# A change to a kernel

A Trainium2 kernel in raw Bass. Each change is traced through the code before it is run; then its result is given, and at the end why.

## The inputs

From the reference program:

~~~python
kernel_name = 'mk_perceiver_d2_seqx_r8_c82c2b'
~~~

The reference program's inputs, by name, type and shape:

~~~text
x: float32 [128, 32, 128]
ctx_768: float32 [128, 257, 96]
L0_xattn_Wq: float32 [128, 1024]
L0_xattn_Wk: float32 [96, 1024]
L0_xattn_Wv: float32 [96, 1024]
L0_xattn_Wo: float32 [1024, 128]
L0_xattn_bo: float32 [128]
L0_attn_Wq: float32 [128, 16, 64]
L0_attn_Wk: float32 [128, 16, 64]
L0_attn_Wv: float32 [128, 16, 64]
L0_attn_Wo: float32 [16, 64, 128]
L0_attn_proj: float32 [64, 64]
L0_attn_W1: float32 [128, 512]
L0_attn_b1: float32 [512]
L0_attn_W2: float32 [512, 128]
L0_attn_b2: float32 [128]
L0_attn_ln1_g: float32 [128]
L0_attn_ln1_b: float32 [128]
L0_attn_ln2_g: float32 [128]
L0_attn_ln2_b: float32 [128]
L0_ffn_gate_w: float32 [8, 128]
L0_ffn_w1: float32 [8, 128, 128]
L0_ffn_b1: float32 [8, 128]
L0_ffn_w2: float32 [8, 128, 128]
L0_ffn_b2: float32 [8, 128]
L0_ffn_w3: float32 [8, 128, 128]
L0_ffn_b3: float32 [8, 128]
L0_ffn_sw1: float32 [256, 128]
L0_ffn_sw2: float32 [256, 128]
L0_ffn_sw3: float32 [128, 256]
L1_xattn_q_w: float32 [128, 128]
L1_xattn_q_b: float32 [128]
L1_xattn_kv_w: float32 [96, 256]
L1_xattn_kv_b: float32 [256]
L1_xattn_proj_w: float32 [128, 128]
L1_xattn_proj_b: float32 [128]
L1_attn_Wq: float32 [128, 128]
L1_attn_Wk: float32 [128, 128]
L1_attn_Wv: float32 [128, 128]
L1_attn_Wo: float32 [128, 128]
L1_attn_bo: float32 [128]
L1_ffn_gate_w: float32 [32, 128]
L1_ffn_expert_gate: float32 [32, 64, 128]
L1_ffn_expert_up: float32 [32, 64, 128]
L1_ffn_expert_down: float32 [32, 128, 64]
L1_ffn_shared_gate_w: float32 [64, 128]
L1_ffn_shared_up_w: float32 [64, 128]
L1_ffn_shared_down_w: float32 [128, 64]
~~~

## The kernel

This version passes the check below. Parts that the changes do not touch are left out, as marked.

~~~python
from contextlib import ExitStack
import numpy as np
import concourse.bass as bass
from concourse import mybir
F32 = mybir.dt.float32
F32R = mybir.dt.float32r
ACT = mybir.ActivationFunctionType
ALU = mybir.AluOpType
AX = mybir.AxisListType
B, N, D = 128, 32, 128
P = 128
T = B * N // P
# ... lines 13 to 20 left out
EPS_LN = 1e-5
# ... lines 22 to 24 left out
E0, E1 = 8, 32
I1 = 64
def at(ap, t):
    return ap[:, bass.ds(t, 1), :].rearrange("p t n -> p (t n)")
class Chain:
    def __init__(self, eng, sem, per_tile):
        self.eng, self.sem, self.per, self.base, self.n = eng, sem, per_tile, 0, 0
    def tile(self, t):
        self.base, self.n = t * self.per, 0
# ... lines 34 to 42 left out
        sb = lambda n, s: ctx.enter_context(nc.sbuf_tensor(n, s, F32))
        self.x = sb("x", [P, T, D])
        self.stats = sb("stats", [P, T, 6])
        self.mean = sb("mean", [P, T])
        self.half = sb("half", [P, 5, T])
        self.var_eps = sb("var_eps", [P, T])
        self.std = sb("std", [P, T])
        self.rstd = sb("rstd", [P, T])
        self.ident = sb("ident", [P, P])
        self.sems = []
        self.ps = ctx.enter_context(nc.psum_tensor("ps", [P, 8, 512], F32))
    def sem(self, name):
        self.sems.append(self.nc.alloc_semaphore(name))
        return self.sems[-1]
# ... lines 57 to 60 left out
def add_to_x_and_count(nc, k, chain, t, psum, bias, xs=None):
    xt = at(k.x, t)
    chain.done(nc.vector.tensor_tensor(xt, psum, xt, ALU.add))
    chain.done(nc.vector.tensor_tensor(xt, xt, bias, ALU.add))
    nc.vector.nop(nofuse=True)
# ... lines 66 to 81 left out
def rstd_act(nc, k, act, ln):
    act.wait_ge(ln, 3)
    nc.scalar.activation(k.std[:, :], k.var_eps[:, :], ACT.Sqrt).then_inc(ln, 1)
def normalise(nc, k, out, t):
    return nc.vector.tensor_scalar(out, at(k.x, t), k.mean[:, bass.ds(t, 1)], k.rstd[:, bass.ds(t, 1)],
                                   ALU.subtract, ALU.mult)
def split(nc, dve, hi, lo, src, count, n):
    nc.vector.tensor_copy(hi, src).then_inc(count, 1)
    dve.wait_ge(count, n + 1)
    return nc.vector.tensor_tensor(lo, src, hi.bitcast(F32), ALU.subtract)
def product(nc, out, left, right):
    nc.tensor.matmul(out, left[0], right[0], start=True, stop=False)
    nc.tensor.matmul(out, left[0], right[1], start=False, stop=False)
    return nc.tensor.matmul(out, left[1], right[0], start=False, stop=True)
# ... lines 96 to 98 left out
        sb = lambda n, s: ctx.enter_context(nc.sbuf_tensor(f"{name}_{n}", s, F32))
        sem = lambda n: k.sem(f"{name}_{n}")
# ... lines 101 to 104 left out
        w_in = sem("w_in")
        ps = k.ps
# ... lines 107 to 194 left out
        xn = sb("xn", [P, D])
        xnT = sb("xnT", [P, P])
# ... lines 197 to 206 left out
        S_B, T_B, A_B, O_B = 0, 4, 6, 7
        ln, xn_ok, xt_mm, xt_sb = sem("ln"), sem("xn_ok"), sem("xt_mm"), sem("xt_sb")
# ... lines 209 to 211 left out
        out_mm, x_ok, steps, last_ok = sem("out_mm"), sem("x_ok"), sem("steps"), sem("last_ok")
# ... lines 213 to 215 left out
        block = ctx.enter_context(nc.Block())
# ... lines 217 to 358 left out
            def turned(t):
                dve.wait_ge(xt_mm, t + 1)
                nc.vector.tensor_copy(xnT[:, :], ps[:, T_B + 1, 0:P]).then_inc(xt_sb, 1)
# ... lines 362 to 367 left out
            def inverse(u, b):
                dve.wait_ge(exp_ok, 4 * u + 4)
                nc.vector.reciprocal(rden[:, b, :], den[:, b, :]).then_inc(rd_ok, 1)
# ... lines 371 to 420 left out
            def moved(v, b, j):
                act.wait_ge(o_mm, v + 1)
                nc.scalar.copy(oT[:, j, :, b, :], ps[:, O_B, 0:NQ * P].rearrange("c (h n) -> c h n", n=N)
                               ).then_inc(o_sb, 1)
# ... lines 425 to 451 left out
            def tile(t, j, fills, first=False, x_after=True, last=False):
                for b in range(SEQ):
                    normal(4 * t + b, b, j)
                    if b == 0 and not first:
                        spread_last(t - 1, 1 - j)
# ... lines 457 to 461 left out
def stage_heads(nc, k, w, ctx_t, ctx_l, last_mask, scratch, next_loads):
    name = "l1"
    with ExitStack() as ctx:
        sb = lambda n, s: ctx.enter_context(nc.sbuf_tensor(f"{name}_{n}", s, F32))
        sem = lambda n: k.sem(f"{name}_{n}")
        ps = k.ps
        scale = DH1 ** -0.5
# ... lines 469 to 473 left out
        w_in = sem("w_in")
        with ExitStack() as prep:
            psb = lambda n, s: prep.enter_context(nc.sbuf_tensor(f"{name}_{n}", s, F32))
# ... lines 477 to 485 left out
            def _(sp):
                for dst, src in loads:
                    sp.dma_start(dst[:], src).then_inc(w_in, 16)
                sp.wait_ge(w_in, 16 * len(loads))
# ... lines 490 to 519 left out
        xn, xnT, qT = sb("xn", [P, D]), sb("xnT", [P, P]), sb("qT", [P, P])
        shift = sb("shift", [P, T])
# ... lines 522 to 531 left out
        S_B, T_B, KV_B, O_B = 0, 4, 6, 7
        X_AT, Q_AT, OUT_AT = 0, P, 2 * P
        ln, sh_ok, xn_ok, xt_mm, xt_sb = sem("ln"), sem("sh_ok"), sem("xn_ok"), sem("xt_mm"), sem("xt_sb")
# ... lines 535 to 538 left out
        lt_ok, last_ok, out_mm, x_ok = sem("lt_ok"), sem("last_ok"), sem("out_mm"), sem("x_ok")
        m_in, cleared, lp_set, w_out, lw_in = sem("m_in"), sem("cleared"), sem("lp_set"), sem("w_out"), sem("lw_in")
        next_in, ones_ok = sem("next_in"), sem("ones_ok")
        ctx_in = [sem("ctx_in0"), sem("ctx_in1")]
        block = ctx.enter_context(nc.Block())
# ... lines 544 to 685 left out
            def inverse(v, b):
                dve.wait_ge(exp_ok, 4 * v + 4)
                nc.vector.reciprocal(rden[:, b, :], den[:, b, :]).then_inc(rd_ok, 1)
            def moved(v, b):
                for kt in range(2):
                    dve.wait_ge(t_mm, 2 * v + kt + 1)
                    nc.vector.tensor_copy(pT[:, b % 2, kt, :], ps[:, T_B + kt, :]).then_inc(pt_ok, 1)
# ... lines 693 to 734 left out
            def normal(t):
                nc.scalar.activation(xn[:, :], at(k.x, t), ACT.Identity, bias=shift[:, bass.ds(t, 1)],
                                     scale=k.rstd[:, bass.ds(t, 1)]).then_inc(xn_ok, 1)
            def turned(t):
                act.wait_ge(xt_mm, t + 1)
                nc.scalar.copy(xnT[:, :], ps[:, T_B, X_AT:X_AT + P]).then_inc(xt_sb, 1)
# ... lines 741 to 832 left out
def stage_performer(nc, k, bufs):
    dn = float(DH0) ** -0.25
    with ExitStack() as ctx:
        sb = lambda n, s: ctx.enter_context(nc.sbuf_tensor(f"enc_{n}", s, F32))
        ps = k.ps
        res = sb("res", [P, T, D])
        negmx = sb("negmx", [P, 1])
        NF = FF // P
        w1, w2, b1, rows = [bufs[n] for n in ("w1", "w2", "b1", "rows")]
        with ExitStack() as att:
# ... lines 843 to 848 left out
            shift = sb("shift", [P, T])
            W_Q, W_DQ, W_K, W_DK, W_V = range(5)
            with ExitStack() as prep:
                psb = lambda n, s: prep.enter_context(nc.sbuf_tensor(f"enc_{n}", s, F32))
# ... lines 853 to 855 left out
                xn4 = psb("xn4", [P, 2, 4, D])
# ... lines 857 to 860 left out
                halves = psem("halves")
# ... lines 862 to 923 left out
                    def group(g, j):
                        dve.wait_ge(xh_ok, g + 1)
                        nc.vector.tensor_tensor(group_of(1, g), four(4 + j), group_of(0, g).bitcast(F32),
                                                ALU.subtract).then_inc(xl_ok, 1)
# ... lines 928 to 965 left out
                    def high(g, j):
                        act.wait_ge(xt_mm, g + 1)
                        nc.scalar.copy(group_of(0, g), four(4 + j)).then_inc(xh_ok, 1)
# ... lines 969 to 988 left out
            eq, ek = sb("eq", [P, 1024]), sb("ek", [P, 1024])
# ... lines 990 to 1023 left out
                def turn(pair, src, sem):
                    for c in range(8):
                        last = nc.tensor.transpose(ps[:, pair + c // 4, (c % 4) * P:(c % 4) * P + P],
                                                   src[:, c * P:c * P + P], k.ident[:, :])
                    last.then_inc(sem, 1)
# ... lines 1029 to 1183 left out
        with ExitStack() as net:
            sb = lambda n, s: net.enter_context(nc.sbuf_tensor(f"net_{n}", s, F32))
            sem = lambda n: k.sem(f"net_{n}")
            PART = 4
# ... lines 1188 to 1193 left out
            low, m = sb("low", [P, 2, 512]), sb("m", [P, 2, 512])
            hT = sb("hT", [P, 2, NF, 512])
            (ln, w_mm, set_ok, n_ok, tr_mm, tr_ok, up_mm, low_ok, m_ok, h_ok, y_mm, y_ok, base_ok, sum_ok) = [sem(n) for n in (
                "ln w_mm set_ok n_ok tr_mm tr_ok up_mm low_ok m_ok h_ok y_mm y_ok base_ok sum_ok").split()]
            T_B, U_B, Y_B = 0, 2, 6
# ... lines 1199 to 1205 left out
                def turn(g, j):
                    pe.wait_ge(n_ok, PART * g + PART)
                    for n in range(PART):
                        last = nc.tensor.transpose(ps[:, T_B + j, n * P:n * P + P], n4[:, j, n, :], k.ident[:, :])
                    last.then_inc(tr_mm, 1)
                def up(g, j, c, reused):
                    if reused:
                        pe.wait_ge(h_ok, NF * g + c - NF + 1)
                    nc.tensor.matmul(ps[:, U_B + c, :], w1g[:, c * P:c * P + P], nT[:, j, :], start=True,
                                     stop=True).then_inc(up_mm, 1)
# ... lines 1216 to 1309 left out
                def turned(g, j):
                    act.wait_ge(tr_mm, g + 1)
                    nc.scalar.copy(nT[:, j, :], ps[:, T_B + j, :]).then_inc(tr_ok, 1)
# ... lines 1313 to 1353 left out
        with ExitStack() as end:
            sem = lambda n: k.sem(f"fin_{n}")
            PART = 4
# ... lines 1357 to 1359 left out
            ln, sh_ok, n_ok, g_ok, x_ok = sem("ln"), sem("sh_ok"), sem("n_ok"), sem("g_ok"), sem("x_ok")
# ... lines 1361 to 1374 left out
            def _(pool):
                for g in range(NG):
                    pool.wait_ge(n_ok, g + 1)
                    n = n4[:, g % 2, :, :]
                    nc.gpsimd.tensor_tensor(n, n, rows[:, 3:4, :].to_broadcast([P, PART, D]), ALU.mult).then_inc(g_ok, 1)
# ... lines 1380 to 1394 left out
    mine, other = s[:, :, :, None].to_broadcast(shape), s[:, :, None, :].to_broadcast(shape)
# ... lines 1396 to 1407 left out
    xn, xnT = sb("xn_r", [P, 2, D]), sb("xnT_r", [P, 2, P])
    xn_ok, xt_mm, xt_sb, lg_mm = sem("xn_ok_r"), sem("xt_mm_r"), sem("xt_sb_r"), sem("lg_mm")
    ps = k.ps
# ... lines 1411 to 1421 left out
    def vector(dve):
        with dve.Fori(0, T // 2) as i:
            for j in range(2):
                dve.wait_ge(xt_mm, 2 * i + j + 1)
                normalise(nc, k, xn[:, j, :], 2 * i + j).then_inc(xn_ok, 1)
# ... lines 1427 to 1433 left out
def stage_moe0(nc, k, w):
    ED = E0 * D
    with ExitStack() as ctx:
        sb = lambda n, s: ctx.enter_context(nc.sbuf_tensor(f"m0_{n}", s, F32))
        ps = k.ps
# ... lines 1439 to 1443 left out
        loads = [(w1, w["w1"]), (w2, w["w2"]), (w3, w["w3"]), (b1, w["b1"]), (b2, w["b2"]), (b3, w["b3"]),
                 (sw12, w["sw12"]), (sw3, w["sw3"])]
        with ExitStack() as r:
            rsb = lambda n, s: r.enter_context(nc.sbuf_tensor(f"m0_{n}", s, F32))
            rsem = lambda n: k.sem(f"m0_{n}")
            gate, lower = rsb("gate", [P, E0]), rsb("lower", [P, E0, E0])
            lg, mx = rsb("lg", [P, T, E0]), rsb("mx", [P, T])
            gt, eq = rsb("gt", [P, T, E0, E0]), rsb("eq", [P, T, E0, E0])
            g_in, w_in, ln, st, ex = rsem("g_in"), rsem("w_in"), rsem("ln"), rsem("st"), rsem("ex")
            logits = ps[:, 4, :]
            tensor, vector, scalar, lg_mm = router_logits(nc, k, r, "m0", gate[:, :], g_in, E0, logits, rsb, rsem)
# ... lines 1455 to 1464 left out
            def _(pe):
                pe.wait_ge(g_in, 32)
                tensor(pe)
            @block.scalar
            def _(act):
                rstd_act(nc, k, act, ln)
                scalar(act)
                act.wait_ge(st, 2)
                nc.scalar.activation(lg[:, :, :], lg[:, :, :], ACT.Exp).then_inc(ex, 1)
            @block.vector
            def _(dve):
                rstd_dve(nc, k, dve, ln, EPS_LN)
                vector(dve)
                wide = [P, T, E0]
# ... lines 1479 to 1495 left out
        with ExitStack() as m:
            sb = lambda n, s: m.enter_context(nc.sbuf_tensor(f"m0_{n}", s, F32))
            sem = lambda n: k.sem(f"m0_{n}")
            xn, xnT = sb("xn", [P, D]), sb("xnT", [P, P])
            z, hT, g3, mb3, x2 = sb("z", [P, ED]), sb("hT", [P, ED]), sb("g3", [P, ED]), sb("mb3", [P, ED]), sb("x2", [P, ED])
# ... lines 1501 to 1505 left out
            H1, X3, HT, UP, XT = 0, 2, 4, 6, 7
# ... lines 1507 to 1511 left out
            def _(pe):
                def turn(t):
                    pe.wait_ge(xn_ok, t + 1)
                    nc.tensor.transpose(ps[:, XT, 0:P], xn[:, :], k.ident[:, :]).then_inc(xt_mm, 1)
                def wide(pair, wt, s):
# ... lines 1517 to 1562 left out
            def _(act):
                def turn(t):
                    act.wait_ge(xt_mm, t + 1)
                    nc.scalar.copy(xnT[:, :], ps[:, XT, 0:P]).then_inc(xt_sb, 1)
# ... lines 1567 to 1584 left out
            def _(dve):
# ... lines 1586 to 1588 left out
                def weigh(t):
# ... lines 1590 to 1593 left out
                def step(t, nxt=True, nxt2=True):
                    chain.tile(t)
                    xt = at(k.x, t)
# ... lines 1597 to 1646 left out
def stage_alibi(nc, k, bufs):
    with ExitStack() as ctx:
        sb = lambda n, s: ctx.enter_context(nc.sbuf_tensor(f"al_{n}", s, F32))
        sem = lambda n: k.sem(f"al_{n}")
        ps = k.ps
        wq, wk, wv, wo, bo, alibi, hm4 = bufs
        DA = DH1 + 1
        wqs = sb("wqs", [P, D])
        shift = sb("shift", [P, T])
        xn, xnT = sb("xn", [P, D]), sb("xnT", [P, 2, P])
# ... lines 1657 to 1667 left out
        S_B, KQ_B, V_B, O_B, X_B = 0, 4, 5, 6, 7
# ... lines 1669 to 1671 left out
        block = ctx.enter_context(nc.Block())
        def steps(step):
# ... lines 1674 to 1687 left out
        def _(pe):
            def scores(t):
# ... lines 1690 to 1721 left out
            def step(t, j, has):
# ... lines 1723 to 1729 left out
                if has(3):
                    pe.wait_ge(xn_ok, t + 4)
                    nc.tensor.transpose(ps[:, X_B, 0:P], xn[:, :], k.ident[:, :]).then_inc(xt_mm, 1)
# ... lines 1733 to 1735 left out
                if has(-1):
                    pe.wait_ge(at_ok, t)
                    if has(3):
                        pe.wait_ge(xt_sb, t + 4)
                    nc.tensor.matmul(ps[:, X_B, W_AT:W_AT + D], aT[:, :], wo[:, :], start=True, stop=True).then_inc(wo_mm, 1)
# ... lines 1741 to 1745 left out
        def _(act):
            def normal(t):
                nc.scalar.activation(xn[:, :], at(k.x, t), ACT.Identity, bias=shift[:, bass.ds(t, 1)],
                                     scale=k.rstd[:, bass.ds(t, 1)]).then_inc(xn_ok, 1)
            def step(t, j, has):
                if has(3):
                    act.wait_ge(xt_mm, t + 4)
                if has(-1):
                    act.wait_ge(at_mm, t)
                    nc.scalar.copy(aT[:, :], ps[:, X_B, A_AT:A_AT + P]).then_inc(at_ok, 1)
                if has(3):
                    nc.scalar.copy(xnT[:, 1 - j, :], ps[:, X_B, 0:P]).then_inc(xt_sb, 1)
# ... lines 1758 to 1761 left out
                if has(2):
                    act.wait_ge(kq_mm, t + 3)
                    nc.scalar.copy(kq[:, :, :], ps[:, KQ_B, 0:2 * P].rearrange("p (a q) -> p a q", a=2)).then_inc(kq_ok, 1)
# ... lines 1765 to 1775 left out
        def _(dve):
# ... lines 1777 to 1781 left out
            def exponents(t):
                dve.wait_ge(s_mm, t + 1)
                nc.vector.tensor_reduce(by_head(mx[:, :, None])[:, :, :, 0], s_all, AX.X, ALU.max).then_inc(mx_ok, 1)
                dve.wait_ge(mx_ok, t + 1)
                dve.wait_ge(pt_ok, t)
                nc.vector.tensor_tensor(by_head(e[:, :, :]), s_all,
                                        by_head(mx[:, :, None]).to_broadcast([P, HG, HG, N]),
                                        ALU.subtract).then_inc(sub_ok, 1)
            def residual(t):
                dve.wait_ge(bo_ok, t + 1)
                dve.wait_ge(wo_mm, t + 1)
                xt = at(k.x, t)
                nc.vector.tensor_tensor(xt, ps[:, X_B, W_AT:W_AT + D], xt, ALU.add).then_inc(x_ok, 1)
            def turn(t, j):
                dve.wait_ge(exp_ok, t + 1)
                nc.vector.transpose(pT[:, j, :, :].rearrange("p h n -> p (h n)"),
                                    e[:, :, :].rearrange("p h n -> p (h n)")).then_inc(pt_ok, 1)
            def count(t):
                dve.wait_ge(x_ok, t + 2)
                nc.vector.nop(nofuse=True)
                nc.vector.bn_stats(at(k.stats, t), at(k.x, t))
            def divide(t):
                dve.wait_ge(o_mm, t + 1)
                src = ps[:, O_B, 0:H * DA].rearrange("p (h d) -> p h d", h=H)
                nc.vector.reciprocal(rec[:, :, None], src[:, :, DH1:DA]).then_inc(rec_ok, 1)
                dve.wait_ge(rec_ok, t + 1)
                nc.vector.tensor_tensor(o[:, :, :], src[:, :, 0:DH1], rec[:, :, None].to_broadcast([P, H, DH1]),
                                        ALU.mult).then_inc(o_ok, 1)
            def step(t, j, has):
# ... lines 1811 to 1814 left out
                if has(1):
                    turn(t + 1, 1 - j)
                if has(-1):
                    count(t - 1)
                if has(0):
                    divide(t)
            dve.sem_inc(sub_ok, 1)
            dve.sem_inc(x_ok, 1)
            run(dve, step)
        @block.gpsimd
        def _(pool):
            def step(t, j, has):
                if has(2):
                    pool.wait_ge(kq_ok, t + 3)
                    shape = [P, SEQ, HG, N]
                    nc.gpsimd.tensor_tensor(kbd[:, :, :, :], kq[:, 0, :].rearrange("p (b n) -> p b n", b=SEQ)[
                        :, :, None, :].to_broadcast(shape), hm4[:, None, :, None].to_broadcast(shape),
                        ALU.mult).then_inc(kbd_ok, 1)
                    xt = at(k.x, t + 2)
# ... lines 1834 to 2079 stand in the diff
        block = ctx.enter_context(nc.Block())
        @block.sync
        def _(sp):
            sp.dma_start(out_dram.rearrange("(t p) d -> p t d", p=P), k.x[:, :, :]).then_inc(stored, 16)
            sp.wait_ge(stored, 16)
def program(nc, d, out, scratch):
    with ExitStack() as ctx:
        k = Core(nc, ctx)
        with ExitStack() as layer0:
            enc, enc_loads = performer_weights(nc, layer0, {n[2:]: a for n, a in d.items() if n.startswith("e_")})
            stage_xattn(nc, k, {n[3:]: a for n, a in d.items() if n.startswith("a0_")},
                        d["ctx_q"], d["ctx_k"], d["ctx_l"], d["last_mask"], scratch, enc_loads, d["x"], d["ident"])
            stage_performer(nc, k, enc)
        stage_moe0(nc, k, {n[2:]: a for n, a in d.items() if n.startswith("m_")})
        k.clear_sems()
        with ExitStack() as layer1:
# ... lines 2096 to 2101 left out
def layout(v):
# ... lines 2103 to 2114 left out
    d = {"x": x, "ident": np.eye(P, dtype=f), "ctx_t": ctx_t, "ctx_q": ctx_q, "ctx_k": ctx_k, "ctx_l": ctx_l,
# ... lines 2116 to 2142 left out
    lower = np.broadcast_to(np.tril(np.ones((8, 8), f), -1), (P, 8, 8))
    up = lambda n: np.asarray(v[n]).transpose(2, 0, 1).reshape(D, -1)
# ... lines 2145 to 2163 left out
    wd = np.zeros(((E1 + 2) * I1, D), f)
# ... lines 2165 to 2180 left out
~~~

## The check

Each version is built for the chip and then run in the instruction-level simulator with its race detector on. The run must end, and the outputs must be finite and agree with the reference within bounds. A version can fail by a data race, a semaphore race, a deadlock, NaN or inf, wrong values, a read of memory that it has not written, or a refusal by the build. The simulator fills memory that was never written with NaN and refuses most reads of bytes that still belong to an earlier tile. The race detector takes semaphore waits and drains, with what follows from them, as order. Queue order serves between TensorE's matmuls and transposes, except in the row-tile case below; on another engine it does not order a compute instruction's write after an earlier compute instruction's read, whatever the distance. It also counts as data races, when nothing orders them, two engines on one PSUM bank and 32-partition quadrant, reads included; two matmuls from different row tiles of one tiling mode into one bank and quadrant; and two Pool instructions in which different Q7 cores both read or both write the same 16 partitions, the cores being counted from each operand's start partition. A wait on an engine's compute instruction covers its earlier compute instructions. Most reads of SBUF or PSUM bytes last written under another tensor's name are refused, padding included.

## Change 1, to the kernel above

~~~diff
--- before.py
+++ after.py
@@ -1834,246 +1834,375 @@
                     nc.gpsimd.tensor_tensor(xt, xt, bo[:, :], ALU.add).then_inc(bo_ok, 1)
             run(pool, step)
 def stage_moe1(nc, k, w):
-    EG = 8
-    UNITS = [8, 8, 8, 8, 1]
-    NU = len(UNITS)
-    COLS = (E1 + 1) * I1
-    NPAIR = E1 // 2
+    UNITS, START = [8, 8, 6, 6, 5], [0, 8, 16, 22, 28]
+    NU, NX, NG = len(UNITS), E1 + 1, 8
+    COLS = NX * I1
+    NCH = E1 // 2 + 1
+    RANKED, RANK_OPS = 4, 14
     with ExitStack() as ctx:
         sb = lambda n, s: ctx.enter_context(nc.sbuf_tensor(f"m1_{n}", s, F32))
+        sbr = lambda n, s: ctx.enter_context(nc.sbuf_tensor(f"m1_{n}", s, F32R))
+        sem = lambda n: k.sem(f"m1_{n}")
         ps = k.ps
-        comb = sb("comb", [P, T, E1 + 1])
-        wg, wu, wd = sb("wg", [P, COLS]), sb("wu", [P, COLS]), sb("wd", [P, NPAIR + 1, D])
-        wide = ctx.enter_context(nc.sbuf_tensor("m1_wide", [P, 4, E1 * I1], F32R))
-        loads = [(wg, w["wg"]), (wu, w["wu"]), (wd, w["wd"])]
-        with ExitStack() as r:
-            rsb = lambda n, s: r.enter_context(nc.sbuf_tensor(f"m1_{n}", s, F32))
-            rsem = lambda n: k.sem(f"m1_{n}")
-            gate, lower = rsb("gate", [P, E1]), rsb("lower", [P, 8, 8])
-            sc, rest = rsb("sc", [P, T, E1]), rsb("rest", [P, T, E1])
-            gs, gm = rsb("gs", [P, T, 8]), rsb("gm", [P, T, 8])
-            top = rsb("top", [P, T, 8])
-            tot = rsb("tot", [P, T])
-            gt, eq = rsb("gt", [P, T, 8, 8]), rsb("eq", [P, T, 8, 8])
-            halves = rsem("halves")
-            g_in, w_in, ln, st, sg = rsem("g_in"), rsem("w_in"), rsem("ln"), rsem("st"), rsem("sg")
-            logits = ps[:, 4:6, :].rearrange("p a b -> p (a b)")
-            tensor, vector, scalar, lg_mm = router_logits(nc, k, r, "m1", gate[:, :], g_in, E1, logits, rsb, rsem)
-            block = r.enter_context(nc.Block())
-            @block.sync
-            def _(sp):
-                sp.dma_start(gate[:, :], w["gate"]).then_inc(g_in, 16)
-                sp.dma_start(lower[:, :, :], w["lower"]).then_inc(g_in, 16)
-                for dst, src in loads:
-                    sp.dma_start(dst[:], src).then_inc(w_in, 16)
-                sp.wait_ge(g_in, 32)
-                sp.wait_ge(w_in, 16 * len(loads))
-            @block.tensor
-            def _(pe):
-                pe.wait_ge(g_in, 32)
-                tensor(pe)
-            @block.scalar
-            def _(act):
-                rstd_act(nc, k, act, ln)
-                scalar(act)
-                act.wait_ge(lg_mm, T + 2)
-                nc.scalar.activation(sc[:, :, :].rearrange("p t e -> p (t e)"), logits, ACT.Sigmoid).then_inc(sg, 1)
-            @block.vector
-            def _(dve):
-                rstd_dve(nc, k, dve, ln, EPS_LN)
-                vector(dve)
-                dve.wait_ge(w_in, 16 * len(loads))
-                for n, src in enumerate((wg, wu)):
-                    split(nc, dve, wide[:, 2 * n, :], wide[:, 2 * n + 1, :], src[:, 0:E1 * I1], halves, n)
-                dve.wait_ge(g_in, 32)
-                dve.wait_ge(sg, 1)
-                four = sc[:, :, :].rearrange("p t (g e) -> p t g e", g=8)
-                nc.vector.tensor_reduce(gs[:, :, :], four, AX.X, ALU.add).then_inc(st, 1)
-                dve.wait_ge(st, 1)
-                ranked_mask(nc, dve, st, gs, gt[:, :, :, :], eq[:, :, :, :], lower, gm[:, :, :], 8, 4, 1)
-                nc.vector.tensor_tensor(four, four, gm[:, :, :, None].to_broadcast([P, T, 8, 4]), ALU.mult).then_inc(st, 1)
-                dve.wait_ge(st, 7)
-                for t in range(T):
-                    last = nc.vector.max(top[:, t, :], sc[:, t, :])
-                last.then_inc(st, 1)
-                dve.wait_ge(st, 8)
-                for t in range(T):
-                    last = nc.vector.match_replace(out=rest[:, t, :], in_to_replace=top[:, t, :], in_values=sc[:, t, :],
+        wg, wu, wd = sb("wg", [P, COLS]), sb("wu", [P, COLS]), sb("wd", [P, NCH, D])
+        wide = sbr("wide", [P, 4, COLS])
+        xs, xt = sbr("xs", [P, T, 2, P]), sbr("xt", [P, 2, 2, P])
+        gate, lower = sb("gate", [P, E1]), sb("lower", [P, NG, NG])
+        xn4, xf4 = sb("xn4", [P, 2, 4, D]), sb("xf4", [P, 2, 4, P])
+        shift = sb("shift", [P, T])
+        sc = sb("sc", [P, T, E1])
+        rest, ms = sb("rest", [P, RANKED, E1]), sb("ms", [P, RANKED, E1])
+        gs, gm, top = sb("gs", [P, RANKED, NG]), sb("gm", [P, RANKED, NG]), sb("top", [P, RANKED, 8])
+        tot = sb("tot", [P, RANKED])
+        gt, eq = sb("gt", [P, RANKED, NG, NG]), sb("eq", [P, RANKED, NG, NG])
+        comb = sb("comb", [P, T, NX])
+        comb_t = sb("comb_t", [P, 2, NX])
+        sg, hh, hT = sb("sg", [P, 2, 512]), sb("hh", [P, 2, 512]), sb("hT", [P, 2, 512])
+        (g_in, w_in, ln, sh_ok, xv_ok, xa_ok, xt_mm, xf_ok, xh_ok, xl_ok, lg_mm, sg_sc, wh_ok, wl_ok, ones_ok, rk) = [sem(n) for n in (
+            "g_in w_in ln sh_ok xv_ok xa_ok xt_mm xf_ok xh_ok xl_ok lg_mm sg_sc wh_ok wl_ok ones_ok rk").split()]
+        (xt_ok, gu_mm, sg_ok, hh_raw, hh_ok, tr_mm, tr_ok, dn_mm, cb_ok, x_ok) = [sem(n) for n in (
+            "xt_ok gu_mm sg_ok hh_raw hh_ok tr_mm tr_ok dn_mm cb_ok x_ok").split()]
+        G_B, T_B, ACC = 0, 4, 6
+        X_B, L_B = 0, 2
+        LOADED = 16 * 3
+        logits = ps[:, L_B:L_B + 2, :]
+        group = lambda m, g: xs[:, 4 * g:4 * g + 4, m, :]
+        four = lambda b: ps[:, b, :].rearrange("p (t q) -> p t q", t=4)
+        block = ctx.enter_context(nc.Block())
+        @block.sync
+        def _(sp):
+            sp.dma_start(gate[:, :], w["gate"]).then_inc(g_in, 16)
+            sp.dma_start(lower[:, :, :], w["lower"]).then_inc(g_in, 16)
+            for dst, src in ((wg, w["wg"]), (wu, w["wu"]), (wd, w["wd"])):
+                sp.dma_start(dst[:], src).then_inc(w_in, 16)
+            sp.wait_ge(g_in, 32)
+            sp.wait_ge(w_in, LOADED)
+        @block.tensor
+        def _(pe):
+            def route(g):
+                pe.wait_ge(xf_ok, g + 1)
+                for n in range(4):
+                    t = 4 * g + n
+                    at_t = (t % 16) * E1
+                    last = nc.tensor.matmul(ps[:, L_B + t // 16, at_t:at_t + E1], xf4[:, g % 2, n, :], gate[:, :],
+                                            start=True, stop=True)
+                last.then_inc(lg_mm, 1)
+            def gates(g, j):
+                n, c = UNITS[g] * I1, START[g] * I1
+                b = G_B + 2 * ((NU * j + g) % 2)
+                for half in range(2):
+                    last = product(nc, ps[:, b + half, 0:n], [xt[:, j, m, :] for m in range(2)],
+                                   [wide[:, 2 * half + m, c:c + n] for m in range(2)])
+                last.then_inc(gu_mm, 1)
+            def chunks(g):
+                return [(c, min(P, (UNITS[g] - 2 * c) * I1)) for c in range((UNITS[g] + 1) // 2)]
+            def turn_h(g, j, v):
+                par = (NU * j + g) % 2
+                pe.wait_ge(hh_ok, v + 1)
+                for c, n in chunks(g):
+                    if n < P:
+                        nc.tensor.nop(nofuse=True)
+                    last = nc.tensor.transpose(ps[0:n, T_B + par, c * P:c * P + P], hh[:, par, c * P:c * P + n],
+                                               k.ident[:, :])
+                last.then_inc(tr_mm, 1)
+            def down(g, j, v):
+                par = (NU * j + g) % 2
+                pe.wait_ge(tr_ok, v + 1)
+                for c, n in chunks(g):
+                    last = nc.tensor.matmul(ps[:, ACC, 0:D], hT[0:n, par, c * P:c * P + P], wd[0:n, START[g] // 2 + c, :],
+                                            start=g == 0 and c == 0, stop=n < P)
+                last.then_inc(dn_mm, 1)
+            def tile(t, j, first=False, last=False):
+                for g in range(NU):
+                    v = NU * t + g
+                    if g < NU - 1:
+                        gates(g + 1, j)
+                    elif not last:
+                        pe.wait_ge(xt_ok, t + 2)
+                        gates(0, 1 - j)
+                    if g > 0:
+                        if g == 1 and not first:
+                            pe.wait_ge(x_ok, t)
+                        down(g - 1, j, v - 1)
+                    elif not first:
+                        down(NU - 1, 1 - j, v - 1)
+                    turn_h(g, j, v)
+            pe.wait_ge(g_in, 32)
+            for g in range(NG):
+                if g > 1:
+                    pe.wait_ge(xf_ok, g - 1)
+                pe.wait_ge(xv_ok, g + 1)
+                pe.wait_ge(xa_ok, g + 1)
+                for n in range(4):
+                    last = nc.tensor.transpose(ps[:, X_B + g % 2, n * P:n * P + P], xn4[:, g % 2, n, :], k.ident[:, :])
+                last.then_inc(xt_mm, 1)
+                if g:
+                    route(g - 1)
+            route(NG - 1)
+            pe.wait_ge(wl_ok, 2)
+            pe.wait_ge(xt_ok, 1)
+            pe.wait_ge(xf_ok, NG)
+            gates(0, 0)
+            pe.wait_ge(sg_sc, 2)
+            tile(0, 0, first=True)
+            with pe.Fori(0, T // 2 - 1) as i:
+                tile(2 * i + 1, 1)
+                tile(2 * i + 2, 0)
+            tile(T - 1, 1, last=True)
+            down(NU - 1, 1, NU * T - 1)
+        @block.scalar
+        def _(act):
+            def normal(g):
+                if g > 1:
+                    act.wait_ge(xt_mm, g - 1)
+                for n in (2, 3):
+                    t = 4 * g + n
+                    last = nc.scalar.activation(xn4[:, g % 2, n, :], k.x[:, t, :], ACT.Identity, bias=shift[:, t:t + 1],
+                                                scale=k.rstd[:, t:t + 1])
+                last.then_inc(xa_ok, 1)
+            def turned(g):
+                act.wait_ge(xt_mm, g + 1)
+                if g > 1:
+                    act.wait_ge(xl_ok, g - 1)
+                    act.wait_ge(lg_mm, g - 1)
+                nc.scalar.copy(xf4[:, g % 2, :, :], four(X_B + g % 2)).then_inc(xf_ok, 1)
+            def sigmoids(half):
+                act.wait_ge(lg_mm, 4 * half + 4)
+                nc.scalar.activation(sc[:, 16 * half:16 * half + 16, :].rearrange("p t e -> p (t e)"), logits[:, half, :],
+                                     ACT.Sigmoid).then_inc(sg_sc, 1)
+            def silu(g, j, v):
+                par, n = (NU * j + g) % 2, UNITS[g] * I1
+                act.wait_ge(gu_mm, v + 1)
+                nc.scalar.activation(sg[:, par, 0:n], ps[:, G_B + 2 * par, 0:n], ACT.Silu).then_inc(sg_ok, 1)
+            def moved(g, j, v):
+                par, whole = (NU * j + g) % 2, (UNITS[g] // 2) * P
+                act.wait_ge(tr_mm, v + 1)
+                if UNITS[g] % 2:
+                    nc.scalar.copy(hT[0:I1, par, whole:whole + P], ps[0:I1, T_B + par, whole:whole + P])
+                nc.scalar.copy(hT[:, par, 0:whole], ps[:, T_B + par, 0:whole]).then_inc(tr_ok, 1)
+            def tile(t, j, last=False):
+                for g in range(NU):
+                    v = NU * t + g
+                    if g < NU - 1:
+                        silu(g + 1, j, v + 1)
+                    elif not last:
+                        silu(0, 1 - j, v + 1)
+                    moved(g, j, v)
+            rstd_act(nc, k, act, ln)
+            act.wait_ge(sh_ok, 1)
+            normal(0)
+            for g in range(NG):
+                if g < NG - 1:
+                    normal(g + 1)
+                turned(g)
+                if g == NG // 2:
+                    sigmoids(0)
+            sigmoids(1)
+            silu(0, 0, 0)
+            with act.Fori(0, T // 2 - 1) as i:
+                tile(2 * i, 0)
+                tile(2 * i + 1, 1)
+            tile(T - 2, 0)
+            tile(T - 1, 1, last=True)
+        @block.vector
+        def _(dve):
+            def normal(g):
+                if g > 1:
+                    dve.wait_ge(xt_mm, g - 1)
+                for n in (0, 1):
+                    last = normalise(nc, k, xn4[:, g % 2, n, :], 4 * g + n)
+                last.then_inc(xv_ok, 1)
+            def low(g):
+                dve.wait_ge(xh_ok, g + 1)
+                nc.vector.tensor_tensor(group(1, g), xf4[:, g % 2, :, :], group(0, g).bitcast(F32),
+                                        ALU.subtract).then_inc(xl_ok, 1)
+            def of(ap, t0, n):
+                return ap[:, bass.ds(t0, n), :]
+            def group_sums(t0, n, base):
+                nc.vector.tensor_reduce(gs[:, 0:n, :], of(sc, t0, n).rearrange("p t (g e) -> p t g e", g=NG), AX.X,
+                                        ALU.add).then_inc(rk, 1)
+            def compared(t0, n, base):
+                mine = gs[:, 0:n, :, None].to_broadcast([P, n, NG, NG])
+                other = gs[:, 0:n, None, :].to_broadcast([P, n, NG, NG])
+                dve.wait_ge(rk, base + 1)
+                nc.vector.tensor_tensor(gt[:, 0:n, :, :], other, mine, ALU.is_gt).then_inc(rk, 1)
+                nc.vector.tensor_tensor(eq[:, 0:n, :, :], other, mine, ALU.is_equal).then_inc(rk, 1)
+            def ties(t0, n, base):
+                dve.wait_ge(rk, base + 3)
+                nc.vector.tensor_tensor(eq[:, 0:n, :, :], eq[:, 0:n, :, :],
+                                        lower[:, None, :, :].to_broadcast([P, n, NG, NG]), ALU.mult).then_inc(rk, 1)
+            def ahead(t0, n, base):
+                dve.wait_ge(rk, base + 4)
+                nc.vector.tensor_tensor(gt[:, 0:n, :, :], gt[:, 0:n, :, :], eq[:, 0:n, :, :], ALU.add).then_inc(rk, 1)
+            def ranks(t0, n, base):
+                dve.wait_ge(rk, base + 5)
+                nc.vector.tensor_reduce(gm[:, 0:n, :], gt[:, 0:n, :, :], AX.X, ALU.add).then_inc(rk, 1)
+            def kept(t0, n, base):
+                dve.wait_ge(rk, base + 6)
+                nc.vector.tensor_scalar(gm[:, 0:n, :], gm[:, 0:n, :], 4.0, None, ALU.is_lt).then_inc(rk, 1)
+            def masked(t0, n, base):
+                scores = of(sc, t0, n).rearrange("p t (g e) -> p t g e", g=NG)
+                dve.wait_ge(rk, base + 7)
+                nc.vector.tensor_tensor(ms[:, 0:n, :].rearrange("p t (g e) -> p t g e", g=NG), scores,
+                                        gm[:, 0:n, :, None].to_broadcast([P, n, NG, 4]), ALU.mult).then_inc(rk, 1)
+            def best(t0, n, base):
+                dve.wait_ge(rk, base + 8)
+                nc.vector.nop(nofuse=True)
+                for m in range(n):
+                    last = nc.vector.max(top[:, m, :], ms[:, m, :])
+                last.then_inc(rk, 1)
+            def without(t0, n, base):
+                dve.wait_ge(rk, base + 9)
+                nc.vector.nop(nofuse=True)
+                for m in range(n):
+                    last = nc.vector.match_replace(out=rest[:, m, :], in_to_replace=top[:, m, :], in_values=ms[:, m, :],
                                                    imm_value=-1.0)
-                last.then_inc(st, 1)
-                dve.wait_ge(st, 9)
-                nc.vector.scalar_tensor_tensor(rest[:, :, :], rest[:, :, :], 0.0, sc[:, :, :], ALU.is_lt,
-                                               ALU.mult).then_inc(st, 1)
-                dve.wait_ge(st, 10)
-                nc.vector.tensor_reduce(tot[:, :], rest[:, :, :], AX.X, ALU.add).then_inc(st, 1)
-                dve.wait_ge(st, 11)
-                nc.vector.tensor_scalar(tot[:, :], tot[:, :], 1e-12, None, ALU.max).then_inc(st, 1)
-                dve.wait_ge(st, 12)
-                nc.vector.reciprocal(tot[:, :], tot[:, :]).then_inc(st, 1)
-                dve.wait_ge(st, 13)
-                nc.vector.memset(comb[:, :, E1:E1 + 1], 1.0)
-                nc.vector.tensor_tensor(comb[:, :, 0:E1], rest[:, :, :], tot[:, :, None].to_broadcast([P, T, E1]), ALU.mult)
-        with ExitStack() as m:
-            sb = lambda n, s: m.enter_context(nc.sbuf_tensor(f"m1_{n}", s, F32))
-            sem = lambda n: k.sem(f"m1_{n}")
-            xn, xnT = sb("xn", [P, D]), sb("xnT", [P, 2, P])
-            xh, xl = [m.enter_context(nc.sbuf_tensor(f"m1_{n}", [P, 2, P], F32R)) for n in ("xh", "xl")]
-            xh_ok, xs_ok = sem("xh_ok"), sem("xs_ok")
-            sg, hh, hT = sb("sg", [P, 2, 512]), sb("hh", [P, 2, 512]), sb("hT", [P, 2, 512])
-            comb_t = sb("comb_t", [P, 2, E1 + 1])
-            (xn_ok, xt_mm, xt_sb, gu_mm, sg_ok, hh_raw, hh_ok, tr_mm, tr_ok, dn_mm, out_mm, x_ok, steps) = [sem(n) for n in (
-                "xn_ok xt_mm xt_sb gu_mm sg_ok hh_raw hh_ok tr_mm tr_ok dn_mm out_mm x_ok steps").split()]
-            G_B, T_B, ACC, XT = 0, 4, 6, 7
-            block = m.enter_context(nc.Block())
-            @block.tensor
-            def _(pe):
-                def turn(t):
-                    pe.wait_ge(xn_ok, t + 1)
-                    nc.tensor.transpose(ps[:, XT, 0:P], xn[:, :], k.ident[:, :]).then_inc(xt_mm, 1)
-                def gates(g, j, v):
-                    n, c = UNITS[g] * I1, EG * I1 * g
-                    b = G_B + 2 * ((NU * j + g) % 2)
-                    if UNITS[g] > 1:
-                        for half in range(2):
-                            last = product(nc, ps[:, b + half, 0:n], (xh[:, j, :], xl[:, j, :]),
-                                           [wide[:, 2 * half + m, c:c + n] for m in range(2)])
+                last.then_inc(rk, 1)
+            def chosen(t0, n, base):
+                dve.wait_ge(rk, base + 10)
+                nc.vector.scalar_tensor_tensor(rest[:, 0:n, :], rest[:, 0:n, :], 0.0, ms[:, 0:n, :], ALU.is_lt,
+                                               ALU.mult).then_inc(rk, 1)
+            def totals(t0, n, base):
+                dve.wait_ge(rk, base + 11)
+                nc.vector.tensor_reduce(tot[:, 0:n], rest[:, 0:n, :], AX.X, ALU.add).then_inc(rk, 1)
+            def clipped(t0, n, base):
+                dve.wait_ge(rk, base + 12)
+                nc.vector.tensor_scalar(tot[:, 0:n], tot[:, 0:n], 1e-12, None, ALU.max).then_inc(rk, 1)
+            def inverse(t0, n, base):
+                dve.wait_ge(rk, base + 13)
+                nc.vector.reciprocal(tot[:, 0:n], tot[:, 0:n]).then_inc(rk, 1)
+            def combined(t0, n, base):
+                dve.wait_ge(rk, base + 14)
+                nc.vector.tensor_tensor(of(comb, t0, n)[:, :, 0:E1], rest[:, 0:n, :],
+                                        tot[:, 0:n, None].to_broadcast([P, n, E1]), ALU.mult).then_inc(cb_ok, 1)
+            def rank_first(part, g, t0, n, base):
+                if part == 0:
+                    if g == 0:
+                        group_sums(t0, n, base)
+                    elif g == 1:
+                        compared(t0, n, base)
+                    elif g == 2:
+                        ties(t0, n, base)
+                    elif g == 3:
+                        ahead(t0, n, base)
                     else:
-                        for half, wt in enumerate((wg, wu)):
-                            last = nc.tensor.matmul(ps[:, b + half, 0:n], xnT[:, j, :], wt[:, c:c + n],
-                                                    start=True, stop=True)
-                    last.then_inc(gu_mm, 1)
-                def turn_h(g, j, v):
-                    par = (NU * j + g) % 2
-                    pe.wait_ge(hh_ok, v + 1)
-                    if UNITS[g] == 1:
-                        nc.tensor.nop(nofuse=True)
-                    for c in range(max(UNITS[g] // 2, 1)):
-                        n = min(P, UNITS[g] * I1)
-                        last = nc.tensor.transpose(ps[0:n, T_B + par, c * P:c * P + P], hh[:, par, c * P:c * P + n],
-                                                   k.ident[:, :])
-                    last.then_inc(tr_mm, 1)
-                def down(g, j, v):
-                    par = (NU * j + g) % 2
-                    pe.wait_ge(tr_ok, v + 1)
-                    for c in range(max(UNITS[g] // 2, 1)):
-                        n = min(P, UNITS[g] * I1)
-                        last = nc.tensor.matmul(ps[:, ACC, 0:D], hT[0:n, par, c * P:c * P + P], wd[0:n, 4 * g + c, :],
-                                                start=g == 0 and c == 0, stop=g == NU - 1)
-                    last.then_inc(dn_mm, 1)
-                def tile(t, j, first=False, last=False):
-                    for g in range(NU):
-                        v = NU * t + g
-                        if g < NU - 1:
-                            gates(g + 1, j, v + 1)
-                        elif not last:
-                            pe.wait_ge(xs_ok, t + 2)
-                            gates(0, 1 - j, v + 1)
-                        if g == 1 and not last:
-                            turn(t + 1)
-                        if g > 0:
-                            if g == 1 and not first:
-                                pe.wait_ge(x_ok, t)
-                            down(g - 1, j, v - 1)
-                        elif not first:
-                            down(NU - 1, 1 - j, v - 1)
-                        turn_h(g, j, v)
-                turn(0)
-                pe.wait_ge(xs_ok, 1)
-                gates(0, 0, 0)
-                tile(0, 0, first=True)
-                with pe.Fori(0, T // 2 - 1) as i:
-                    tile(2 * i + 1, 1)
-                    tile(2 * i + 2, 0)
-                tile(T - 1, 1, last=True)
-                down(NU - 1, 1, NU * T - 1)
-            @block.scalar
-            def _(act):
-                def turn(t, j):
-                    act.wait_ge(xt_mm, t + 1)
-                    nc.scalar.copy(xnT[:, j, :], ps[:, XT, 0:P]).then_inc(xt_sb, 1)
-                def silu(g, j, v):
-                    par, n = (NU * j + g) % 2, UNITS[g] * I1
-                    act.wait_ge(gu_mm, v + 1)
-                    nc.scalar.activation(sg[:, par, 0:n], ps[:, G_B + 2 * par, 0:n], ACT.Silu).then_inc(sg_ok, 1)
-                def moved(g, j, v):
-                    par = (NU * j + g) % 2
-                    p, n = (P, 512) if UNITS[g] > 1 else (I1, P)
-                    act.wait_ge(tr_mm, v + 1)
-                    nc.scalar.copy(hT[0:p, par, 0:n], ps[0:p, T_B + par, 0:n]).then_inc(tr_ok, 1)
-                def tile(t, j, last=False):
-                    for g in range(NU):
-                        v = NU * t + g
-                        if g < NU - 1:
-                            silu(g + 1, j, v + 1)
-                        elif not last:
-                            silu(0, 1 - j, v + 1)
-                        if g == 1 and not last:
-                            turn(t + 1, 1 - j)
-                        moved(g, j, v)
-                turn(0, 0)
-                silu(0, 0, 0)
-                with act.Fori(0, T // 2 - 1) as i:
-                    tile(2 * i, 0)
-                    tile(2 * i + 1, 1)
-                tile(T - 2, 0)
-                tile(T - 1, 1, last=True)
-            @block.vector
-            def _(dve):
-                def weights(t, j):
-                    nc.vector.tensor_scalar(comb_t[:, j, :], at(comb, t), 1.0, None, ALU.mult)
-                def up(g, j, v):
-                    par, n = (NU * j + g) % 2, UNITS[g] * I1
-                    dve.wait_ge(sg_ok, v + 1)
-                    nc.vector.tensor_tensor(hh[:, par, 0:n], ps[:, G_B + 2 * par + 1, 0:n], sg[:, par, 0:n],
-                                            ALU.mult).then_inc(hh_raw, 1)
-                def parts(t, j):
-                    dve.wait_ge(xt_sb, t + 1)
-                    split(nc, dve, xh[:, j, :], xl[:, j, :], xnT[:, j, :], xh_ok, t).then_inc(xs_ok, 1)
-                def out(t):
-                    dve.wait_ge(dn_mm, NU * t + NU)
-                    nc.vector.tensor_tensor(at(k.x, t), ps[:, ACC, 0:D], at(k.x, t), ALU.add).then_inc(x_ok, 1)
-                def tile(t, j, first=False, last=False, last2=False):
-                    for g in range(NU):
-                        v = NU * t + g
-                        if g < NU - 1:
-                            up(g + 1, j, v + 1)
-                        elif not last:
-                            up(0, 1 - j, v + 1)
-                        if g == 0 and not first:
-                            out(t - 1)
-                        if g == 0 and not last:
-                            weights(t + 1, 1 - j)
-                        if g == 1 and not last:
-                            parts(t + 1, 1 - j)
-                        if g == 2 and not last and not last2:
-                            dve.wait_ge(xt_mm, t + 2)
-                            normalise(nc, k, xn[:, :], t + 2).then_inc(xn_ok, 1)
-                normalise(nc, k, xn[:, :], 0).then_inc(xn_ok, 1)
-                weights(0, 0)
-                parts(0, 0)
-                up(0, 0, 0)
-                dve.wait_ge(xt_mm, 1)
-                normalise(nc, k, xn[:, :], 1).then_inc(xn_ok, 1)
-                tile(0, 0, first=True)
-                with dve.Fori(0, T // 2 - 2) as i:
-                    tile(2 * i + 1, 1)
-                    tile(2 * i + 2, 0)
-                tile(T - 3, 1)
-                tile(T - 2, 0, last2=True)
-                tile(T - 1, 1, last=True)
-                out(T - 1)
-            @block.gpsimd
-            def _(pool):
-                def weigh(g, j, v):
-                    par, n = (NU * j + g) % 2, UNITS[g]
-                    pool.wait_ge(hh_raw, v + 1)
-                    h = hh[:, par, 0:n * I1].rearrange("p (e i) -> p e i", e=n)
-                    nc.gpsimd.tensor_tensor(h, h, comb_t[:, j, EG * g:EG * g + n, None].to_broadcast([P, n, I1]),
-                                            ALU.mult).then_inc(hh_ok, 1)
-                with pool.Fori(0, T // 2) as i:
-                    for j in range(2):
-                        for g in range(NU):
-                            weigh(g, j, NU * (2 * i + j) + g)
+                        ranks(t0, n, base)
+                        kept(t0, n, base)
+                elif g == 0:
+                    masked(t0, n, base)
+                    best(t0, n, base)
+                elif g == 1:
+                    without(t0, n, base)
+                elif g == 2:
+                    chosen(t0, n, base)
+                    totals(t0, n, base)
+                elif g == 3:
+                    clipped(t0, n, base)
+                    inverse(t0, n, base)
+                else:
+                    combined(t0, n, base)
+            def weights(t, j, ranked):
+                dve.wait_ge(cb_ok, ranked)
+                nc.vector.tensor_scalar(comb_t[:, j, :], at(comb, t), 1.0, None, ALU.mult)
+            def up(g, j, v):
+                par, n = (NU * j + g) % 2, UNITS[g] * I1
+                dve.wait_ge(sg_ok, v + 1)
+                nc.vector.tensor_tensor(hh[:, par, 0:n], ps[:, G_B + 2 * par + 1, 0:n], sg[:, par, 0:n],
+                                        ALU.mult).then_inc(hh_raw, 1)
+            def out(t):
+                dve.wait_ge(dn_mm, NU * t + NU)
+                nc.vector.tensor_tensor(at(k.x, t), ps[:, ACC, 0:D], at(k.x, t), ALU.add).then_inc(x_ok, 1)
+            def tile(t, j, ranked, rank=None, first=False, last=False):
+                for g in range(NU):
+                    v = NU * t + g
+                    if g < NU - 1:
+                        up(g + 1, j, v + 1)
+                    elif not last:
+                        up(0, 1 - j, v + 1)
+                    if g == 0 and not first:
+                        out(t - 1)
+                    if g == 0 and not last:
+                        weights(t + 1, 1 - j, ranked)
+                    if rank is not None:
+                        part, t0, base = rank
+                        rank_first(part, g, t0, 2, base)
+            nc.vector.memset(comb[:, :, E1:NX], 1.0).then_inc(ones_ok, 1)
+            rstd_dve(nc, k, dve, ln, EPS_LN)
+            nc.vector.scalar_tensor_tensor(shift[:, :], k.mean[:, :], -1.0, k.rstd[:, :], ALU.mult,
+                                           ALU.mult).then_inc(sh_ok, 1)
+            normal(0)
+            for g in range(NG):
+                if g < NG - 1:
+                    normal(g + 1)
+                low(g)
+                if g == 2:
+                    dve.wait_ge(w_in, LOADED)
+                    for n, src in enumerate((wg, wu)):
+                        nc.vector.tensor_copy(wide[:, 2 * n, :], src[:, :]).then_inc(wh_ok, 1)
+            dve.wait_ge(g_in, 32)
+            dve.wait_ge(sg_sc, 1)
+            group_sums(0, RANKED, 0)
+            compared(0, RANKED, 0)
+            ties(0, RANKED, 0)
+            ahead(0, RANKED, 0)
+            ranks(0, RANKED, 0)
+            kept(0, RANKED, 0)
+            masked(0, RANKED, 0)
+            best(0, RANKED, 0)
+            without(0, RANKED, 0)
+            chosen(0, RANKED, 0)
+            totals(0, RANKED, 0)
+            clipped(0, RANKED, 0)
+            inverse(0, RANKED, 0)
+            combined(0, RANKED, 0)
+            dve.wait_ge(ones_ok, 1)
+            weights(0, 0, 1)
+            up(0, 0, 0)
+            dve.wait_ge(sg_sc, 2)
+            tile(0, 0, 1, first=True)
+            with dve.Fori(0, T // 2 - 2) as i:
+                base = RANK_OPS * i + RANK_OPS
+                tile(2 * i + 1, 1, i + 1, rank=(0, 2 * i + 4, base))
+                tile(2 * i + 2, 0, i + 1, rank=(1, 2 * i + 4, base))
+            tile(T - 3, 1, T // 2 - 1)
+            tile(T - 2, 0, T // 2 - 1)
+            tile(T - 1, 1, None, last=True)
+            out(T - 1)
+        @block.gpsimd
+        def _(pool):
+            def high(g):
+                pool.wait_ge(xf_ok, g + 1)
+                nc.gpsimd.tensor_copy(group(0, g), xf4[:, g % 2, :, :]).then_inc(xh_ok, 1)
+            def tile_in(t, j):
+                nc.gpsimd.tensor_copy(xt[:, j, :, :], xs[:, bass.ds(t, 1), :, :].rearrange(
+                    "p t m q -> p (t m) q")).then_inc(xt_ok, 1)
+            def weigh(g, j, v):
+                par, n = (NU * j + g) % 2, UNITS[g]
+                pool.wait_ge(hh_raw, v + 1)
+                h = hh[:, par, 0:n * I1].rearrange("p (e i) -> p e i", e=n)
+                nc.gpsimd.tensor_tensor(h, h, comb_t[:, j, START[g]:START[g] + n, None].to_broadcast([P, n, I1]),
+                                        ALU.mult).then_inc(hh_ok, 1)
+            def tile(t, j, first=False, last=False):
+                for g in range(NU):
+                    weigh(g, j, NU * t + g)
+                    if g == 1 and not last:
+                        if not first:
+                            pool.wait_ge(gu_mm, NU * t)
+                        tile_in(t + 1, 1 - j)
+            for g in range(NG):
+                high(g)
+                if g in (3, 5):
+                    n = (g - 3) // 2
+                    pool.wait_ge(wh_ok, n + 1)
+                    nc.gpsimd.tensor_tensor(wide[:, 2 * n + 1, :], (wg, wu)[n][:, :], wide[:, 2 * n, :].bitcast(F32),
+                                            ALU.subtract).then_inc(wl_ok, 1)
+            pool.wait_ge(xl_ok, NG)
+            tile_in(0, 0)
+            tile(0, 0, first=True)
+            with pool.Fori(0, T // 2 - 1) as i:
+                tile(2 * i + 1, 1)
+                tile(2 * i + 2, 0)
+            tile(T - 1, 1, last=True)
 def stage_store(nc, k, out_dram):
     with ExitStack() as ctx:
         stored = k.sem("stored")
~~~

### Trace

1. Hunks in order. Constants: UNITS becomes [8,8,6,6,5] with START [0,8,16,22,28]. Buffers: one flat allocation instead of the nested router and main parts, with new xs, xt, xn4, xf4, shift, ms and four-tile ranking scratch. Semaphores: 26 names. PSUM: X_B 0-1, L_B 2-3, then G_B 0-3, T_B 4-5, ACC 6. PE: grouped transposes, `route`, `gates`, `turn_h`, `down`. ACT: `normal`, `turned`, `sigmoids`, `silu`, `moved`. DVE: `normal`, `low`, weight copies, ranking pieces inside the tile loop. Pool: `high`, low weight parts, `tile_in`, `weigh`.

2. Space. wg+wu+wd 25600, wide 33792, xs 32768, xt 2048, xn4+xf4 8192, sc 4096, comb 4224, sg/hh/hT 12288, the rest about 4.2K: about 127 KB. Core adds about 19 KB. The usable 208 KiB leaves over 60 KB; the allocation of layer 1's other weights is left out.

3. Indices. The units sum to 33 = NX. The last group has c = 28*64 = 1792 and n = 320, ending at 2112 = COLS. `START[g] // 2 + c` gives chunks 0-3, 4-7, 8-10, 11-13 and 14-16. In group 4, `chunks` gives widths 128, 128, 64, so expert 32 uses `wd[0:64, 16, :]`, the row block that the old code used. `stop=n < P` is true only there, and start only at chunk 0.

4. Routing pipeline: can xf4 or banks 0-1 be overwritten early? For g=2 PE waits xf_ok 1, so turned(0) has read bank 0. `turned(2)` waits xl_ok 1 and lg_mm 1. low(0) had waited xh_ok 1, so Pool, DVE and PE have all finished with slot 0. `normal(2)` waits xt_mm 1 on both engines. At g=7 the values are xf_ok 6, xl_ok 6, lg_mm 6: same pattern. PE issues transposes g before route(g-1), and turned(g) needs only route(g-2), so there is no cycle.

5. Logits. route(0..3) fill bank 2 and route(4..7) bank 3. `sigmoids(0)` waits lg_mm 4 and reads bank 2 while PE is in bank 3. The tail `gates(0, 0)` takes banks 0-1 after `pe.wait_ge(xf_ok, NG)`; banks 2-3 are first overwritten in tile(0) after `pe.wait_ge(sg_sc, 2)`. No bank is shared.

6. Weights. DVE at g=2 waits w_in 48 and copies both with wh_ok. Pool after high(3) waits wh_ok 1, after high(5) wh_ok 2, and PE waits wl_ok 2. That wait also carries the DVE copies. DVE's low(3) needs only high(3), which precedes Pool's wait. The F32R tensors are written under their own names in F32R, by Pool now for some; the Trainium skill does not say that Pool may not write them. Operands are all SBUF, legal for Pool.

7. xt slots. `tile_in(t + 1, 1 - j)` overwrites the slot of tile t-1. For t=1, Pool waits gu_mm 5: gates 0-4 of tile 0. For t=30 it waits 150, the gates of tiles 0-29. PE waits xt_ok t+2, exactly the count after tile_in(t+1). Is xs complete before tile_in(0)? `pool.wait_ge(xl_ok, NG)` follows low(7), which had waited xh_ok 8. Even the different Q7 cores are covered by that wait.

8. Gate banks and sg/hh. gates(v+1) overwrites the pair of v-1; PE had waited hh_ok v in turn_h(v-1), which implies hh_raw v and sg_ok v, so silu(v-1) and up(v-1) are done. up(v+1) overwrites hh of v-1 after sg_ok v+2, which needs gates(v+1), issued after turn_h(v-1). silu(v+1) after gu_mm v+2 implies up(v-1) has read sg. The parity (5j+g)%2 alternates across a tile edge: g=4,j=0 is 0, then g=0,j=1 is 1.

9. T_B, hT and ACC. turn_h(v) comes after down(v-1), which waits tr_ok v, so moved(v-2) is finished. moved(v) waits tr_mm v+1, which covers down(v-2). For group 4 `moved` copies `[0:64, 256:384]`, just what the 64-wide transpose wrote, then 0:256 in full; tr_ok on the second covers the first. down(0) of tile t waits x_ok t, that is out(t-1); out(t-1) waits dn_mm 5t. out(t-1) stands after up(1) of tile t, whose gates are issued before that wait: no cycle. Matmuls with K=128 and then K=64 into ACC start at the same row and run on one queue; they are not two row tiles of one mode.

10. Ranking counts. The rk increments are 1 group_sums, 3 after compared, 4 ties, 5 ahead, 6 ranks, 7 kept, 8 masked, 9 best, 10 without, 11 chosen, 12 totals, 13 clipped, 14 inverse. RANK_OPS 14 matches, with base 14 at i=0 and 196 at i=13, ending at 210.

11. Is scratch reused on DVE without a wait? gs, gt, eq, gm, ms and top are last read by operations that increment rk and are waited on later in the same batch. rest and tot are last read by `combined`, which increments only cb_ok. At i=0, `weights(2, 0, 1)` waits cb_ok 1 before the batch begins; at iteration i, tile 2i+1 waits cb_ok i+1, the previous batch's combined. So without and totals are ordered after it.

12. comb coverage. The first batch gives tiles 0-3, and iteration i gives 2i+4 and 2i+5. Tile 2i+1 needs weights for 2i+2, ready at cb_ok i+1. i=13 ranks 30 and 31 and gives cb_ok 15; tiles 29 and 30 wait 15. Column 32 comes from the memset, with ones_ok waited before weights(0). comb_t[1-j] is overwritten after out(t-1), whose dn_mm 5t implies weigh(4) of tile t-1. For t=0 that slot has no reader yet. Later batches read sc from half 1; `dve.wait_ge(sg_sc, 2)` precedes tile(0).

13. Start-up. `rstd_dve` is left out, and shift reads k.rstd directly after it; the old normalise also followed it, with only an xt_mm wait visible between. The internals are not judged here. ACT waits sh_ok 1, and that covers rstd. Half of the tokens use x*rstd - mean*rstd instead of subtract-multiply, an fp32 rounding difference that could only flip a near tie. k.x is written by out(0) after PE has consumed xv_ok and xa_ok through the chain.

14. Loop ends: PE covers 0, 1-30, 31; ACT 0-29, 30, 31; DVE 0, 1-28, 29, 30, 31; Pool 0, 1-30, 31. The counts agree at 160 units.

15. Weighing: no fault found. The riskiest new access is the reuse of rest across batches by DVE, closed by `dve.wait_ge(cb_ok, ranked)` in weights; next is xt, closed by `pool.wait_ge(gu_mm, NU * t)`. What doubt remains lies in the unprinted end of rstd_dve, F32R writes from Pool and near ties in the routing. The forecast is that the version passes.

Verdict before the run: it passes the check (chance of passing: 82 in 100).

### Result

The version passed the check. It also gave the right result on a Trainium2 chip.

## Why change 1 passed

A near version failed with a semaphore race:

~~~text
SemaphoreRace: PE (I-9422) waits for semaphore $165 m1_xn_ok >= 2, which can be met by DVE (I-10057) (incremented it to 1), DVE (I-10059) (incremented it to 2) and also by Activation (I-9864) (incremented it to 3), Activation (I-9866) (incremented it to 4): on hardware the wait may pass after either.
~~~

From that version to this one (the hunks that bear on the fault; 2 others are left out):

~~~diff
--- before.py
+++ after.py
@@ -1859,6 +1859,6 @@
         comb_t = sb("comb_t", [P, 2, NX])
         sg, hh, hT = sb("sg", [P, 2, 512]), sb("hh", [P, 2, 512]), sb("hT", [P, 2, 512])
-        (g_in, w_in, ln, sh_ok, xn_ok, xt_mm, xf_ok, xh_ok, xl_ok, lg_mm, sg_sc, wh_ok, wl_ok, ones_ok, rk) = [sem(n) for n in (
-            "g_in w_in ln sh_ok xn_ok xt_mm xf_ok xh_ok xl_ok lg_mm sg_sc wh_ok wl_ok ones_ok rk").split()]
+        (g_in, w_in, ln, sh_ok, xv_ok, xa_ok, xt_mm, xf_ok, xh_ok, xl_ok, lg_mm, sg_sc, wh_ok, wl_ok, ones_ok, rk) = [sem(n) for n in (
+            "g_in w_in ln sh_ok xv_ok xa_ok xt_mm xf_ok xh_ok xl_ok lg_mm sg_sc wh_ok wl_ok ones_ok rk").split()]
         (xt_ok, gu_mm, sg_ok, hh_raw, hh_ok, tr_mm, tr_ok, dn_mm, cb_ok, x_ok) = [sem(n) for n in (
             "xt_ok gu_mm sg_ok hh_raw hh_ok tr_mm tr_ok dn_mm cb_ok x_ok").split()]
@@ -1932,5 +1932,6 @@
                 if g > 1:
                     pe.wait_ge(xf_ok, g - 1)
-                pe.wait_ge(xn_ok, 2 * g + 2)
+                pe.wait_ge(xv_ok, g + 1)
+                pe.wait_ge(xa_ok, g + 1)
                 for n in range(4):
                     last = nc.tensor.transpose(ps[:, X_B + g % 2, n * P:n * P + P], xn4[:, g % 2, n, :], k.ident[:, :])
@@ -1959,5 +1960,5 @@
                     last = nc.scalar.activation(xn4[:, g % 2, n, :], k.x[:, t, :], ACT.Identity, bias=shift[:, t:t + 1],
                                                 scale=k.rstd[:, t:t + 1])
-                last.then_inc(xn_ok, 1)
+                last.then_inc(xa_ok, 1)
             def turned(g):
                 act.wait_ge(xt_mm, g + 1)
@@ -2011,5 +2012,5 @@
                 for n in (0, 1):
                     last = normalise(nc, k, xn4[:, g % 2, n, :], 4 * g + n)
-                last.then_inc(xn_ok, 1)
+                last.then_inc(xv_ok, 1)
             def low(g):
                 dve.wait_ge(xh_ok, g + 1)
~~~

The easiest place to break is the start-up handoff of `xn4`. For each group DVE writes tiles `(0, 1)` and Activation writes tiles `(2, 3)`, and PE transposes all four. Both engines call `normal(0)` and then `normal(1)` with no `xt_mm` wait, because that wait stands under `if g > 1`. Either engine can therefore run one group ahead.

The near version had both engines increment `xn_ok`, and PE waited for `2 * g + 2`. At g=0 the value 2 may be one increment from each engine, or both from DVE. In the second case Activation's tiles 2 and 3 may be unwritten. The message names this: DVE I-10057 and I-10059 bring the count to 1 and 2, while Activation I-9864 and I-9866 also increment it.

This version has `pe.wait_ge(xv_ok, g + 1)` and `pe.wait_ge(xa_ok, g + 1)`. Each semaphore has one incrementing engine, so each value names one group's last write on that engine, and `last` covers the earlier one.

The deciding rule, that a wait must not be able to be met by an increment ordered neither after the wait nor after the increments it counted, comes from the message. That engines run unsynchronised is in the Trainium skill's architecture overview. Stale tiles on a chip from the near version are likely but not run.

The trace in hindsight. The pass rested on steps 4 to 12, which order the pipelines and match the counts. None of them asks whether a wait could be met by the wrong engine's increments: `xv_ok` and `xa_ok` appear only in passing in step 13, and step 15 names `rest` and `xt` as the riskiest accesses. The handoff that the near version broke was therefore never closed.

Steps 2 and 13 rested partly on left-out lines: layer 1's allocations and the end of `rstd_dve`. The result settles these for the version run, along with Pool writing F32R tensors and the possible near ties in routing. It built, passed, and gave the right result on a chip.

To carry over. When a change splits the production of one buffer between two engines, check that each counted wait has one incrementing engine, or that neither can run ahead far enough to supply the other's count.
